# A change to a kernel

A Trainium2 kernel in Tile. Each change is traced through the code before it is run; then its result is given, and at the end why.

## The inputs

From the reference program:

~~~python
kernel_name = 'mk_conv_attn_hybrid_d4_conv_nchw96_a7a917'
~~~

The reference program's inputs, by name, type and shape:

~~~text
x: float32 [4, 96, 64, 64]
L0_conv_ln_g: float32 [2, 96]
L0_conv_ln_b: float32 [2, 96]
L0_conv_in_w: float32 [2, 96, 384]
L0_conv_conv_w: float32 [2, 192, 4]
L0_conv_conv_b: float32 [2, 192]
L0_conv_xproj_w: float32 [2, 192, 38]
L0_conv_dt_w: float32 [2, 6, 192]
L0_conv_dt_b: float32 [2, 192]
L0_conv_A_log: float32 [2, 192, 16]
L0_conv_Dp: float32 [2, 192]
L0_conv_out_w: float32 [2, 192, 96]
L0_conv_gp_w: float32 [96, 96]
L0_conv_gp_b: float32 [96]
L0_conv_fus_w: float32 [96, 192]
L0_conv_fus_b: float32 [96]
L0_conv_bn_g: float32 [96]
L0_conv_bn_b: float32 [96]
L1_conv_weight: float32 [96, 96, 96]
L1_conv_bias: float32 [96]
L1_conv_mask: float32 [96, 96, 96]
L2_attn_w1: float32 [192, 96]
L2_attn_bn1_gamma: float32 [192]
L2_attn_bn1_beta: float32 [192]
L2_attn_bn1_mean: float32 [192]
L2_attn_bn1_var: float32 [192]
L2_attn_r: float32 [192, 192]
L2_attn_i: float32 [192, 192]
L2_attn_rb: float32 [192]
L2_attn_ib: float32 [192]
L2_attn_w2: float32 [96, 192]
L2_attn_bn2_gamma: float32 [96]
L2_attn_bn2_beta: float32 [96]
L2_attn_bn2_mean: float32 [96]
L2_attn_bn2_var: float32 [96]
L2_ffn_W1: float32 [384, 96]
L2_ffn_b1: float32 [384]
L2_ffn_W2: float32 [96, 384]
L2_ffn_b2: float32 [96]
L3_attn_w1: float32 [192, 96]
L3_attn_bn1_gamma: float32 [192]
L3_attn_bn1_beta: float32 [192]
L3_attn_bn1_mean: float32 [192]
L3_attn_bn1_var: float32 [192]
L3_attn_r: float32 [192, 192]
L3_attn_i: float32 [192, 192]
L3_attn_rb: float32 [192]
L3_attn_ib: float32 [192]
L3_attn_w2: float32 [96, 192]
L3_attn_bn2_gamma: float32 [96]
L3_attn_bn2_beta: float32 [96]
L3_attn_bn2_mean: float32 [96]
L3_attn_bn2_var: float32 [96]
L3_ffn_W1: float32 [384, 96]
L3_ffn_b1: float32 [384]
L3_ffn_W2: float32 [96, 384]
L3_ffn_b2: float32 [96]
~~~

## The kernel

This version passes the check below. Parts that the changes do not touch are left out, as marked.

~~~python
import math
from contextlib import ExitStack
import concourse.bass as bass
import concourse.tile as tile
from concourse import mybir
from concourse.masks import make_identity
from concourse._compat import with_exitstack
F32 = mybir.dt.float32
F32R = mybir.dt.float32r
I32 = mybir.dt.int32
F16 = mybir.dt.float16
BF16 = mybir.dt.bfloat16
# ... lines 13 to 16 left out
PSUM = bass.MemoryType.PSUM
DRAM = bass.MemoryType.DRAM
B, C, L = 4, 96, 4096
HW = 64
NL = 2
DS = 16
DIN = 192
DTR = 6
TC = 512
NCH = L // TC
H = 192
NI, NJ = 128, 32
CT = C + 2
HID = 384
NHC = HID // 128
EPS = 1e-5
_V_LNG, _V_LNB = 0, 2
_V_GPB, _V_FUSB, _V_BNG, _V_BNB, _V_L1B = 4, 5, 6, 7, 8
_V_ATT = 9
_NV = _V_ATT + 2 * 8
def _load(nc, pool, src, shape, name, dtype=F32):
    t = pool.tile(shape, dtype, name=name, tag=name)
    nc.sync.dma_start(t, src)
    return t
# ... lines 41 to 70 stand in the diff
    nc.gpsimd.memset(mean1, 1.0 / C)
    sel = wp.tile([128, 4, 128], F32R, name="sel", tag="sel")
    nc.vector.tensor_copy(sel, selF)
    aneg = wp.tile([128, NL * 24], F32, name="aneg", tag="aneg")
    nc.scalar.activation(aneg, a_log, AF.Exp)
    nc.vector.tensor_scalar(aneg, aneg, -1.0, None, ALU.mult)
    p_w = ps_mm.tile([128, TC], F32, name="p_w", tag="mm")
    of_w = wp.tile([128, 2, C], F32, name="of_w", tag="of_w")
    for h in range(2):
        nc.tensor.matmul(p_w[:, h * C : (h + 1) * C], out_wT[:, h, :], fus_w, start=True, stop=True)
# ... lines 81 to 91 stand in the diff
        nc.vector.tensor_tensor(t, cw, ig[:, None, 0:DIN].to_broadcast([C + 1, 4, DIN]), ALU.mult)
        wk.append(t)
        t = wp.tile([C + 1, DIN], F32, name=f"wz{l}", tag=f"wz{l}")
        nc.vector.tensor_copy(t, ig[:, DIN:])
        wz.append(t)
    hst, hn_buf = {}, {}
    for l in range(NL):
        for pr in range(2):
            hst[pr, l] = wp.tile([128, 48], F32, name=f"hst{pr}_{l}", tag=f"hst{pr}_{l}")
            nc.gpsimd.memset(hst[pr, l], 0.0)
        for b in range(B):
            hn_buf[b, l] = wp.tile([C + 1, 3 + TC], F32, name=f"hn{b}_{l}", tag=f"hn{b}_{l}")
            nc.gpsimd.memset(hn_buf[b, l][:, 0:3], 0.0)
            nc.gpsimd.memset(hn_buf[b, l][C:, 3:], 1.0)
# ... lines 106 to 153 stand in the diff
        nc.vector.tensor_scalar(vh, ve, -0.5, None, ALU.mult)
        for _ in range(3):
            nc.gpsimd.tensor_tensor(a, r, r, ALU.mult)
# ... lines 157 to 171 stand in the diff
                    r[:, n * 4 + j : n * 4 + j + 1].to_broadcast([128, C]),
                    ident,
# ... lines 174 to 315 stand in the diff
        st = k * 16 + r * 4
        nc.scalar.copy(hst[pr, l][:, st : st + 4], hss[g][:, :, TC - 1])
    def reduce(g):
        unit, k, r, h = steps[2 * g]
        if r == 0:
            pys[unit, k] = ps_y.tile([128, TC], F32, name=f"py_{name(2 * g)}", tag="py")
        hc = hcs.pop(g)
        for i in range(4):
            nc.tensor.matmul(
                pys[unit, k][32 * i : 32 * i + 32], red[:, r, :], hc[:, i, :], start=(r == 0), stop=(r == 3)
# ... lines 326 to 406 stand in the diff
    r = pool.tile(shape, F32, name=f"{name}_r", tag="rs_r")
    nc.scalar.activation(r, ve, AF.Sqrt)
    nc.vector.reciprocal(r, r)
    a = pool.tile(shape, F32, name=f"{name}_a", tag="rs_a")
    nc.vector.tensor_tensor(a, r, r, ALU.mult)
    nc.vector.tensor_tensor(a, a, ve, ALU.mult)
    nc.vector.tensor_scalar(a, a, -0.5, 1.5, ALU.mult, ALU.add)
    nc.vector.tensor_tensor(r, r, a, ALU.mult)
    return r
_TURN = (56, 12, 41, 16, 19, 58, 70, 74, 11, 5, 77, 93, 66, 79, 22)
_QUAD = tuple((32 * u + s) % C for u in range(3) for s in (24, 11, 94, 4, 10))
_ORBITS = (
    ((1, 8), (3, 11), (6, 13)), ((3, 8), (3, 13), (8, 13)), ((0, 4), (5, 9), (10, 14)), ((0, 2), (5, 7), (10, 12)),
# ... lines 420 to 423 left out
NE = len(_EDGES)
NR = len(_TURN)
def _features(ctx, tc, io, w, fd, fstats, xstats, p2, tok):
    nc = tc.nc
    wp = ctx.enter_context(tc.tile_pool(name="nw", bufs=1))
    work = ctx.enter_context(tc.tile_pool(name="nwork", bufs=2))
    feat = ctx.enter_context(tc.tile_pool(name="nfeat", bufs=2))
    big = ctx.enter_context(tc.tile_pool(name="nbig", bufs=1))
    ps = ctx.enter_context(tc.tile_pool(name="nps", bufs=2, space=PSUM))
    ps_y = ctx.enter_context(tc.tile_pool(name="npsy", bufs=3, space=PSUM))
    ps_t = ctx.enter_context(tc.tile_pool(name="npst", bufs=2, space=PSUM))
# ... lines 435 to 438 left out
    def small(name, n=B):
        return work.tile([C, n], F32, name=name, tag=name)
    xmv = work.tile([C, B, 2], F32, name="xmv", tag="xmv")
    fmv = work.tile([C, B, 2], F32, name="fmv", tag="fmv")
    for b in range(B):
        nc.vector.bn_aggr(xmv[:, b, :], xstats[:, b])
        nc.vector.bn_aggr(fmv[:, b, :], fstats[:, b])
    p_g = ps.tile([C, B], F32, name="p_g", tag="ps")
    nc.tensor.matmul(p_g, gp_w, xmv[:, :, 0], start=True, stop=True)
    gp = small("gp")
    nc.scalar.activation(gp, p_g, AF.Relu, bias=vec[:, _V_GPB : _V_GPB + 1])
    p_c = ps.tile([C, B], F32, name="p_c", tag="ps")
    nc.tensor.matmul(p_c, fus_g, gp, start=True, stop=True)
    cb = small("cb")
    nc.vector.tensor_scalar(cb, p_c, vec[:, _V_FUSB : _V_FUSB + 1], None, ALU.add)
    mb = small("mb")
    nc.vector.tensor_tensor(mb, fmv[:, :, 0], cb, ALU.add)
    mu = small("mu", 1)
    nc.vector.tensor_reduce(mu, mb, AX.X, ALU.add)
    nc.vector.tensor_scalar(mu, mu, 1.0 / B, None, ALU.mult)
    dv = small("dv")
    nc.vector.tensor_scalar(dv, mb, mu, None, ALU.subtract)
    nc.vector.tensor_tensor(dv, dv, dv, ALU.mult)
    nc.vector.tensor_tensor(dv, dv, fmv[:, :, 1], ALU.add)
    var = small("var", 1)
    nc.vector.tensor_reduce(var, dv, AX.X, ALU.add)
    nc.vector.tensor_scalar(var, var, 1.0 / B, None, ALU.mult)
# ... lines 466 to 469 left out
    nc.vector.tensor_scalar(shf, cb, mu, scl, ALU.subtract, ALU.mult)
    nc.vector.tensor_scalar(shf, shf, vec[:, _V_BNB : _V_BNB + 1], None, ALU.add)
    wk = wp.tile([128, NE, C], F32, name="wk", tag="wk")
    bias = vec[:, _V_L1B : _V_L1B + 1]
    def weights():
        for k0 in range(0, NE, 10):
            n = min(10, NE - k0)
            ld = {}
            for m in ("bw1", "bm1", "bw2", "bm2"):
                ld[m] = work.tile([128, 10, C], F32, name=f"{m}_{k0}", tag="rows")
                nc.sync.dma_start(ld[m][:, :n, :], io[m][:, k0 : k0 + n, :])
                if m == "bm1":
                    nc.gpsimd.tensor_tensor(wk[:, k0 : k0 + n, :], ld["bw1"][:, :n], ld["bm1"][:, :n], ALU.mult)
                if m == "bm2":
                    nc.gpsimd.tensor_tensor(ld["bw2"][:, :n], ld["bw2"][:, :n], ld["bm2"][:, :n], ALU.mult)
                yield
            nc.gpsimd.tensor_tensor(wk[:, k0 : k0 + n, :], wk[:, k0 : k0 + n, :], ld["bw2"][:, :n], ALU.add)
# ... lines 487 to 490 left out
    def norms(b):
# ... lines 492 to 494 left out
        gst = work.tile([C, NCH, 6], F32, name=f"gst{b}", tag="gst")
        def fetch(ch):
            xt = work.tile([C, TC], F32, name=f"xr_{b}_{ch}", tag="xr", bufs=4)
            nc.sync.dma_start(xt, io["x"][b, :, ch * TC : (ch + 1) * TC])
            nc.sync.dma_start(f[:, ch * TC : (ch + 1) * TC], fd[b][:, ch * TC : (ch + 1) * TC])
            xts.append(xt)
        for ch in range(3):
            fetch(ch)
        yield
        for ch in range(NCH):
            fc = f[:, ch * TC : (ch + 1) * TC]
            nc.scalar.activation(fc, fc, AF.Identity, bias=shf[:, b : b + 1], scale=scl)
            if ch + 3 < NCH:
                fetch(ch + 3)
            yield
            nc.vector.tensor_tensor(fc, fc, xts[ch], ALU.add)
            yield
            nc.vector.bn_stats(gst[:, ch, :], fc)
        gmv = small(f"gmv{b}", 2)
        nc.vector.bn_aggr(gmv, gst)
        p_m = ps.tile([C, 1], F32, name=f"p_m{b}", tag="ps")
        nc.tensor.matmul(p_m, grp, gmv[:, 0:1], start=True, stop=True)
        gm = small(f"gm{b}", 1)
        nc.scalar.copy(gm, p_m)
        yield
        dd = small(f"dd{b}", 1)
        nc.vector.tensor_tensor(dd, gmv[:, 0:1], gm, ALU.subtract)
        nc.vector.scalar_tensor_tensor(dd, dd, dd, gmv[:, 1:2], ALU.mult, ALU.add)
        p_v = ps.tile([C, 1], F32, name=f"p_v{b}", tag="ps")
        nc.tensor.matmul(p_v, grp, dd, start=True, stop=True)
        yield
        gr = _rsqrt(nc, work, p_v, [C, 1], f"gn{b}")
# ... lines 527 to 530 left out
        yield
        NY = 16
        for y0 in range(0, HW, NY):
            ya, ye = y0 + 1 if y0 else 0, min(y0 + NY + 1, HW)
            nc.scalar.activation(gpad[:, ya + 1 : ye + 1, 1 : HW + 1], f3[:, ya:ye], AF.Identity, bias=gs, scale=gr)
            yield
            rows = work.tile([C, NY + 2, HW], F32, name=f"rows{b}_{y0}", tag="rows")
            g = gpad[:, y0 : y0 + NY + 2, :]
            nc.vector.tensor_tensor(rows, g[:, :, 0:HW], g[:, :, 1 : HW + 1], ALU.add)
            yield
            nc.vector.tensor_tensor(rows, rows, g[:, :, 2 : HW + 2], ALU.add)
            yield
            pt = work.tile([C, NY, HW], F32, name=f"pt{b}_{y0}", tag="pt")
            nc.vector.tensor_tensor(pt, rows[:, 0:NY, :], rows[:, 1 : NY + 1, :], ALU.add)
            yield
            nc.vector.tensor_tensor(pt, pt, rows[:, 2 : NY + 2, :], ALU.add)
# ... lines 547 to 550 left out
            yield
    def copies(b, q):
        got = []
        for r in range(NR):
            t = work.tile([128, TC], F32, name=f"cp_{b}_{q}_{r}", tag=f"cp{r}")
            cols = slice(q * TC, (q + 1) * TC)
            nc.sync.dma_start(t[0:C], p2[b][_TURN[r] : _TURN[r] + C, cols])
            nc.sync.dma_start(t[C:], p2[b][_QUAD[r] : _QUAD[r] + 32, cols])
            got.append(t)
        return got
    def to_tokens(b):
# ... lines 562 to 564 left out
        for j0 in range(0, NJ, 4):
# ... lines 566 to 568 left out
            nc.scalar.copy(tt[:, j0 : j0 + 4, 0:C], p_t)
            yield
        nc.sync.dma_start(tok[b], tt)
    def between(b):
        if b:
            yield from to_tokens(b - 1)
        if b + 1 < B:
            yield from norms(b + 1)
    with tc.manual_schedule():
        side = weights()
        for _ in norms(0):
            next(side, None)
        for _ in side:
# ... lines 582 to 584 left out
        for b in range(B):
            side = between(b)
            for q in range(NCH):
                cps, last = nxt, (b, q) == (B - 1, NCH - 1)
# ... lines 589 to 613 left out
        for _ in to_tokens(B - 1):
            pass
def _token_params(nc, wp, prep, ps, io, vec):
    ctr = _load(nc, prep, io["k_center"], [C, C], "tctr")
    prm = []
    for i in range(2):
# ... lines 620 to 641 left out
        at = _V_ATT + i * 8
# ... lines 643 to 661 left out
def _tokens(ctx, tc, io, w, prm, tok, out):
    nc = tc.nc
    wp = ctx.enter_context(tc.tile_pool(name="tw", bufs=1))
    slots = ctx.enter_context(tc.tile_pool(name="tslot", bufs=5))
    work = ctx.enter_context(tc.tile_pool(name="twork", bufs=2))
    ps_x = ctx.enter_context(tc.tile_pool(name="tpsx", bufs=3, space=PSUM))
    ps = ctx.enter_context(tc.tile_pool(name="tps", bufs=5, space=PSUM))
# ... lines 669 to 677 left out
    def slot(name, n=1):
        return slots.tile([128, SLOT], F32, name=name, tag="slot")
    def stats(u, t):
        st = work.tile([128, NJ, 6], F32, name=f"st_{u}", tag="st")
        for j in range(NJ):
            nc.vector.bn_stats(st[:, j, :], t[:, j, 0:C])
        def col(tag):
            return work.tile([128, NJ], F32, name=f"{tag}_{u}", tag=tag)
# ... lines 686 to 694 left out
    def attention(u, d, t):
# ... lines 696 to 698 left out
        for j0 in range(0, NJ, 4):
            p_t = ps.tile([C + 1, 4, 128], F32, name=f"plt_{u}_{j0}", tag="ps")
# ... lines 701 to 704 left out
            for j in range(0, 4, 2):
                p_h = ps.tile([128, 2, H], F32, name=f"ph_{u}_{j0}_{j}", tag="ps")
                for jj in range(2):
                    nc.tensor.matmul(p_h[:, jj, :], tT[:, j + jj, :], d["w1"], start=True, stop=True)
                for jj in range(2):
                    at = j0 + j + jj
# ... lines 711 to 717 left out
            p_a = ps.tile([128, 2, H], F32, name=f"pa_{u}_{j}", tag="ps")
# ... lines 719 to 722 left out
        for h in range(2):
            s = slot(f"a2{h}_{u}").rearrange("p (k h) -> p k h", h=C)
            nc.vector.transpose(s.rearrange("p k h -> p h k"), a1[:, :, h * C : (h + 1) * C].rearrange("p j h -> p h j"))
            a2.append(s)
        vs = slot(f"v_{u}").rearrange("p (k c) -> p k c", c=C)
        NM = 4
        for k0 in range(0, NJ, NM):
            zs = []
            for h in range(2):
# ... lines 732 to 734 left out
                parts = lambda a: a.rearrange("p (g n m) -> p g n m", n=2, m=32)
                px = p_x.rearrange("p k m -> p (k m)")
                x = work.tile([C, NM * 128], F32, name=f"cross_{u}_{k0}_{h}", tag="cross")
                xv, pv = parts(x), parts(px)
                nc.scalar.activation(xv[:, :, 0, :], pv[:, :, 1, :], AF.Identity, scale=d["nid"][h])
                nc.scalar.activation(xv[:, :, 1, :], pv[:, :, 0, :], AF.Identity, bias=d["ib"][h], scale=d["id"][h])
                z = work.tile([C, 2, NM * 128], F32, name=f"zz_{u}_{k0}_{h}", tag="zz", bufs=4)
                nc.vector.scalar_tensor_tensor(z[:, 0, :], px, d["rd"][h], x, ALU.mult, ALU.add)
                nc.vector.scalar_tensor_tensor(z[:, 1, :], px, d["rd"][h], x, ALU.mult, ALU.subtract)
                zr = z.rearrange("p a (g n m) -> p (a g) n m", n=2, m=32)[:, :, 0, :]
                z0, z1 = parts(z[:, 0, :]), parts(z[:, 1, :])
                nc.vector.tensor_scalar(zr, zr, d["rb"][h], 0.0, ALU.add, ALU.max)
                nc.vector.tensor_scalar(z0[:, :, 1, :], z0[:, :, 1, :], 0.0, None, ALU.max)
                nc.vector.tensor_scalar(z1[:, :, 1, :], z1[:, :, 1, :], 0.0, None, ALU.min)
                if k0 == 0:
                    nc.scalar.activation(z0[:, 0, :, 0], pv[:, 0, :, 0], AF.Relu, bias=d["rb"][h], scale=d["rd"][h])
                    nc.vector.memset(z1[:, 0, :, 0], 0.0)
                zs.append(z)
            for k in range(0, NM, 4):
                p_v = ps.tile([128, 4, C], F32, name=f"pv_{u}_{k0}_{k}", tag="ps")
                for kk in range(4):
                    cols = slice((k + kk) * 128, (k + kk + 1) * 128)
                    first = k0 + k + kk == 0
                    if first:
                        nc.tensor.matmul(p_v[:, kk, :], dc, d["sh2"], start=True, stop=False)
                    for n in range(2):
                        for h in range(2):
                            nc.tensor.matmul(
                                p_v[:, kk, :],
                                zs[h][:, n, cols],
                                d["w2"][:, h, :],
                                start=not first and n == 0 and h == 0,
                                stop=n == 1 and h == 1,
                            )
                nc.scalar.copy(vs[:, k0 + k : k0 + k + 4, :], p_v)
        gs = slot(f"g_{u}").rearrange("p (j c) -> p j c", c=C)
        for c0 in range(0, C, 16):
            p_g = ps.tile([128, NJ, 16], F32, name=f"pg_{u}_{c0}", tag="ps")
            for n, ks in ((1, slice(1, NJ)), (0, slice(0, 1))):
                nc.tensor.matmul(p_g[:, ks, :], ibd[:, n, :], vs[:, ks, c0 : c0 + 16], start=True, stop=True)
            nc.vector.transpose(gs[:, :, c0 : c0 + 16].rearrange("p j c -> p c j"), p_g.rearrange("p m c -> p c m"))
        for j0 in range(0, NJ, 4):
            p_o = ps.tile([128, 4, C], F32, name=f"poo_{u}_{j0}", tag="ps")
# ... lines 778 to 780 left out
            nc.vector.tensor_tensor(tj, p_o, tj, ALU.add)
    def ffn(u, d, t):
        m, v, r = stats(f"f{u}", t)
        q = work.tile([128, NJ, C], F8, name=f"lnq_{u}", tag="lnq", bufs=1)
        for j in range(NJ):
            nc.vector.tensor_scalar(
                q[:, j, :], t[:, j, 0:C], m[:, j : j + 1], r[:, j : j + 1], ALU.subtract, ALU.mult, saturate=False
            )
        q16 = slots.tile([128, NJ, C], BF16, name=f"q16_{u}", tag="q16", bufs=1)
        nc.scalar.copy(q16, q)
        for j0 in range(0, NJ, 4):
            p_t = ps.tile([C, 4, 128], BF16, name=f"pqt_{u}_{j0}", tag="ps")
# ... lines 793 to 797 left out
            for hc in range(NHC):
                p_f = ps.tile([128, 512], F32, name=f"pf1_{u}_{j0}_{hc}", tag="ps")
                nc.tensor.matmul(p_f, d["fw1"][:, hc * 128 : (hc + 1) * 128], qT, start=True, stop=True)
                y = work.tile([128, 512], F16, name=f"y16_{u}_{j0}_{hc}", tag="y16")
                nc.scalar.copy(y, p_f)
                nc.vector.tensor_scalar(r1[:, hc, :], y, d["fb1"][:, hc : hc + 1], 0.0, ALU.add, ALU.max)
            hq = work.tile([128, NHC, 512], F8, name=f"hq_{u}_{j0}", tag="hq")
            nc.vector.tensor_copy(hq, r1, saturate=False)
            p_o = ps.tile([128, 4, C], F32, name=f"pf2_{u}_{j0}", tag="ps")
            for j in range(4):
                for hc in range(NHC):
                    nc.tensor.matmul(
                        p_o[:, j, :], hq[:, hc, j * 128 : (j + 1) * 128], d["fw2"][:, hc, :], start=(hc == 0), stop=(hc == NHC - 1)
                    )
            o = work.tile([128, 4 * C], F16, name=f"o16_{u}_{j0}", tag="o16")
            nc.scalar.copy(o, p_o.rearrange("p j c -> p (j c)"))
            o2 = work.tile([128, 4, C], F16, name=f"o2_{u}_{j0}", tag="o2")
            nc.vector.tensor_tensor(o2.rearrange("p j c -> p (j c)"), o, d["fb2"], ALU.add)
            tj = t[:, j0 : j0 + 4, 0:C]
            nc.vector.tensor_tensor(tj, tj, o2, ALU.add)
    ts = {}
    def finish(b):
# ... lines 820 to 822 left out
        for j0 in range(0, NJ, 4):
            p_t = ps.tile([C, 4, 128], F32, name=f"pot_{b}_{j0}", tag="ps")
            for j in range(4):
                nc.tensor.transpose(p_t[:, j, :], t[:, j0 + j, 0:C], ident)
            nc.scalar.copy(ov[:, j0 : j0 + 4, :], p_t)
# ... lines 828 to 831 left out
    for b0 in range(0, B, 2):
# ... lines 833 to 835 left out
        for i in range(NL):
# ... lines 837 to 843 left out
def kernel_body(ctx: ExitStack, tc: tile.TileContext, io, out):
    nc = tc.nc
    cp = ctx.enter_context(tc.tile_pool(name="common", bufs=1))
    dp = ctx.enter_context(tc.tile_pool(name="scratch", bufs=1, space=DRAM))
    w = _shared(nc, cp, io)
    p2 = [dp.tile([2 * C, L], F32, name=f"p2_{b}", tag=f"p2_{b}") for b in range(B)]
    tok = [dp.tile([128, NJ, CT], F32, name=f"tok_{b}", tag=f"tok_{b}") for b in range(B)]
    fd = [dp.tile([C, L], F32, name=f"fd_{b}", tag=f"fd_{b}") for b in range(B)]
    with tc.tile_pool(name="stats", bufs=1) as fp:
        fstats = fp.tile([C, B, NCH, 6], F32, name="fstats", tag="fstats")
        xstats = fp.tile([C, B, NCH, 6], F32, name="xstats", tag="xstats")
        with ExitStack() as c:
            _mamba(c, tc, io, w, fd, fstats, xstats)
        with tc.tile_pool(name="tprm", bufs=1) as wp:
            with ExitStack() as c:
                prep = c.enter_context(tc.tile_pool(name="tprep", bufs=1))
                ps = c.enter_context(tc.tile_pool(name="tpps", bufs=1, space=PSUM))
                _features(c, tc, io, w, fd, fstats, xstats, p2, tok)
                prm = _token_params(nc, wp, prep, ps, io, w["vec"])
# ... lines 863 to 872 left out
def _layout(np, x):
    f = lambda a: np.ascontiguousarray(a)
    g = lambda n: np.asarray(x[n])
    io = {}
    io["x"] = f(g("x").reshape(B, C, L))
    vec = np.zeros((C, _NV), np.float32)
    vec[:, _V_LNG : _V_LNG + 2] = g("L0_conv_ln_g").T
    vec[:, _V_LNB : _V_LNB + 2] = g("L0_conv_ln_b").T
    for at, n in ((_V_GPB, "gp_b"), (_V_FUSB, "fus_b"), (_V_BNG, "bn_g"), (_V_BNB, "bn_b")):
        vec[:, at] = g("L0_conv_" + n)
    vec[:, _V_L1B] = g("L1_conv_bias")
    for i in range(2):
        p = f"L{2 + i}_attn_"
        cols = [np.diagonal(g(p + "r")), np.diagonal(g(p + "i")), g(p + "rb"), g(p + "ib")]
        for k, c in enumerate(cols):
            at = _V_ATT + i * 8 + k * 2
            vec[:, at : at + 2] = c.reshape(2, C).T
    io["vec"] = vec
    io["in_w"] = f(g("L0_conv_in_w"))
    split = lambda a, ax: [np.take(a, np.arange(128), ax), np.take(a, np.r_[128:DIN, 128:DIN], ax)]
    xw = g("L0_conv_xproj_w")
    xw = np.concatenate([xw[:, :, :DTR], np.zeros((NL, DIN, 32 - DTR), np.float32), xw[:, :, DTR:]], axis=2)
    io["xp"] = f(np.stack(split(xw, 1), axis=1))
    dw = g("L0_conv_dt_w")
    io["dt_w"] = np.zeros((NL, 128, 256), np.float32)
    for n in range(2):
# ... lines 899 to 905 stand in the diff
    io["conv_w"] = f(np.broadcast_to(g("L0_conv_conv_w").transpose(0, 2, 1)[:, None], (NL, C + 1, 4, DIN)))
    pv = [split(g("L0_conv_" + n), 1) for n in ("conv_b", "dt_b", "Dp")]
    io["pvec"] = f(np.stack([np.stack(x, axis=1) for x in pv], axis=1).transpose(3, 0, 1, 2).reshape(128, NL * 6))
    io["fus_wT"] = f(g("L0_conv_fus_w").T)
    io["gp_wT"] = f(g("L0_conv_gp_w").T)
    row = lambda r: np.r_[(_TURN[r] + np.arange(C)) % C, (_QUAD[r] + np.arange(32)) % C]
    pairs = np.stack([np.stack([row(e[0]), row(e[1])], axis=1) for e in _EDGES], axis=1)
    flat = np.sort(pairs.reshape(-1, 2), axis=1)
    _, first = np.unique(flat[:, 0] * C + flat[:, 1], return_index=True)
    assert len(first) == C * (C + 1) // 2
    once = np.zeros(len(flat), np.float32)
    once[first] = 1.0
    c, d, once = pairs[:, :, 0], pairs[:, :, 1], once.reshape(pairs.shape[:2])
# ... lines 919 to 921 left out
        io[n + "2"] = f(np.where((once * (c != d))[:, :, None] > 0, a[:, d, c].transpose(1, 2, 0), 0))
    both = lambda n: [g(f"L{2 + i}_{n}") for i in range(2)]
    io["w1T"] = np.zeros((2, C + 1, H), np.float32)
    io["w1T"][:, :C] = np.stack([a.T for a in both("attn_w1")])
    io["w2T"] = f(np.stack([a.T for a in both("attn_w2")]))
    for n, rows in (("bn1", C + 1), ("bn2", C)):
        v = np.stack([np.stack(both(f"attn_{n}_{k}")) for k in ("gamma", "beta", "mean", "var")], axis=1)
        io[n] = f(np.broadcast_to(v[:, None], (2, rows) + v.shape[1:]))
    io["fw1T"] = f(np.stack([a.T for a in both("ffn_W1")]))
    io["fw2T"] = f(np.stack([a.T for a in both("ffn_W2")]))
    io["fb1"] = f(np.stack([a.reshape(NHC, 128).T for a in both("ffn_b1")]))
    io["fb2"] = f(np.stack([np.broadcast_to(np.tile(a, 4), (128, 4 * C)) for a in both("ffn_b2")]))
# ... lines 934 to 945 stand in the diff
    grp = np.kron(np.eye(C // 3), np.full((3, 3), 1.0 / 3.0))
    k["k_group"] = grp.astype(np.float32)
    i = np.arange(NI)
    j = np.arange(NJ)
    m = np.arange(32)
    root = math.sqrt(L)
    f = np.zeros((NI, NJ, 4, 32))
    for q, k1 in ((0, m), (2, 32 + m)):
        th = 2.0 * np.pi / L * ((NJ * i[:, None, None] + j[None, :, None]) * k1 % L)
        f[:, :, q], f[:, :, q + 1] = np.cos(th), -np.sin(th)
    f[:, :, 1, 0] = (1.0 - 2.0 * (i % 2))[:, None]
    f = f.reshape(NI, NJ, 128)
# ... lines 958 to 966 left out
    zero = np.zeros((NJ, 16))
    first = np.block([[np.cos(th), zero, im0, zero], [zero, np.cos(half), zero, -np.sin(half)]])
    two = lambda a, b: np.block([[a, np.zeros((64, 64))], [np.zeros((64, 64)), b]]) / root
    k["k_bd"] = np.concatenate([two(first, whole), two(whole, whole)], axis=1)
    k["k_ibd"] = np.concatenate([two(first, whole).T, two(whole, whole).T], axis=1)
    dc = np.zeros((1, 128))
    dc[0, 0] = root
    k["k_dc"] = dc
    return {n: np.ascontiguousarray(a, np.float32) for n, a in k.items()}
def kernel(**inputs):
# ... lines 977 to 981 left out
    io = {n[3:]: nc.dram_tensor(n, a.shape, F32, kind="ExternalInput").ap() for n, a in arrays.items()}
    out = nc.dram_tensor("out", (B, C, L), F32, kind="ExternalOutput").ap()
# ... lines 984 to 986 left out
    return r.results[0]["out"].reshape(B, C, HW, HW)
~~~

## The check

Each version is built for the chip and then run in the instruction-level simulator with its race detector on. The run must end, and the outputs must be finite and agree with the reference within bounds. A version can fail by a data race, a semaphore race, a deadlock, NaN or inf, wrong values, a read of memory that it has not written, or a refusal by the build. The simulator fills memory that was never written with NaN and refuses most reads of bytes that still belong to an earlier tile. Tile gives a tile its slot at its first write; tiles of one tag take their slots in the order in which the code first writes them, while other ready work may be reordered; a deadlock over slots is found when the kernel is built.

## Change 1, to the kernel above

~~~diff
--- before.py
+++ after.py
@@ -41,30 +41,31 @@
 def _mamba(ctx, tc, io, w, fd, fstats, xstats):
     nc = tc.nc
     wp = ctx.enter_context(tc.tile_pool(name="mw", bufs=1))
-    work = ctx.enter_context(tc.tile_pool(name="mwork", bufs=2))
+    work = ctx.enter_context(tc.tile_pool(name="mwork", bufs=1))
     scan = ctx.enter_context(tc.tile_pool(name="mscan", bufs=2))
     dp = ctx.enter_context(tc.tile_pool(name="mdram", bufs=2, space=DRAM))
     ps_mm = ctx.enter_context(tc.tile_pool(name="mps", bufs=1, space=PSUM))
-    ps_dl = ctx.enter_context(tc.tile_pool(name="mpsdl", bufs=2, space=PSUM))
-    ps_du = ctx.enter_context(tc.tile_pool(name="mpsdu", bufs=1, space=PSUM))
+    ps_q = ctx.enter_context(tc.tile_pool(name="mpsq", bufs=3, space=PSUM))
     ps_y = ctx.enter_context(tc.tile_pool(name="mpsy", bufs=1, space=PSUM))
     vec, ident = w["vec"], w["ident"]
-    def stage(name, shape, tag, at, size):
+    def stage(name, shape, tag, at, size, bufs):
         n = math.prod(shape[1:])
-        t = scan.tile([128, size, TC], F32, name=name, tag=tag).rearrange("p a m -> p (a m)")[: shape[0], at : at + n]
+        t = scan.tile([128, size, TC], F32, name=name, tag=tag, bufs=bufs).rearrange("p a m -> p (a m)")
+        t = t[: shape[0], at : at + n]
         return t.rearrange("p (a m) -> p a m", a=shape[1]) if len(shape) == 3 else t
+    A, HS, HC = ("a", 0, 2, 5), ("hs", 0, 4, 2), ("hc", 0, 4, 2)
     def staged(src, name, *where):
         t = stage(name, *where)
         nc.sync.dma_start(t, src)
         return t
     pv = _load(nc, wp, io["pvec"], [128, NL * 6], "pvec")
-    a_log = staged(io["a_log"], "a_log", [128, NL * 24], "dbx", 0, 2)
+    a_log = staged(io["a_log"], "a_log", [128, NL * 24], *A)
     xp = _load(nc, wp, io["xp"].rearrange("l h c m -> c l h m"), [128, NL, 2, 64], "xp")
     dt_w = _load(nc, wp, io["dt_w"].rearrange("l r d -> r l d"), [128, NL, 256], "dt_w")
     out_w = _load(nc, wp, io["out_w"].rearrange("h c m -> c h m"), [128, 2, C], "out_w")
     fus_w = _load(nc, wp, io["fus_wT"][0:C, :], [C, C], "fus_w")
-    out_wT = staged(io["out_wT"], "out_wT", [C, 2, 128], "hc", 0, 4)
-    selF = staged(io["k_sel"].rearrange("c (j m) -> c j m", j=4), "selF", [128, 4, 128], "dbx", 0, 2)
+    out_wT = staged(io["out_wT"], "out_wT", [C, 2, 128], *HC)
+    selF = staged(io["k_sel"].rearrange("c (j m) -> c j m", j=4), "selF", [128, 4, 128], *A)
     red = _load(nc, wp, io["k_red"].rearrange("c (j m) -> c j m", j=4), [128, 4, 32], "red")
     ctr = _load(nc, wp, io["k_center"], [C, C], "ctr")
     mean1 = wp.tile([C, 1], F32, name="mean1", tag="mean1")
@@ -81,11 +82,11 @@
     nc.scalar.copy(of_w.rearrange("p h c -> p (h c)"), p_w[:, 0 : 2 * C])
     wk, wz = [], []
     for l in range(NL):
-        iw = staged(io["in_w"][l], f"iw{l}", [C, 2 * DIN], "hs", 0, 4)
-        cw = staged(io["conv_w"][l], f"cw{l}", [C + 1, 4, DIN], "hc", 0, 4)
+        iw = staged(io["in_w"][l], f"iw{l}", [C, 2 * DIN], *HS)
+        cw = staged(io["conv_w"][l], f"cw{l}", [C + 1, 4, DIN], *HC)
         p_b = ps_mm.tile([128, TC], F32, name=f"p_b{l}", tag="mm")
         nc.tensor.matmul(p_b[C : C + 1, 0 : 2 * DIN], vec[:, _V_LNB + l : _V_LNB + l + 1], iw, start=True, stop=True)
-        ig = stage(f"ig{l}", [C + 1, 2 * DIN], "dbx", 0, 2)
+        ig = stage(f"ig{l}", [C + 1, 2 * DIN], *A)
         nc.vector.tensor_scalar(ig[:C], iw, vec[:, _V_LNG + l : _V_LNG + l + 1], None, ALU.mult)
         nc.scalar.copy(ig[C:], p_b[C : C + 1, 0 : 2 * DIN])
         t = wp.tile([C + 1, 4, DIN], F32, name=f"wk{l}", tag=f"wk{l}")
@@ -106,48 +107,58 @@
     def col(l, n, k):
         at = l * 6 + n * 2 + (k == 2)
         return pv[:, at : at + 1]
-    def mm(u, shape=None):
-        return ps_mm.tile(shape or [128, TC], F32, name=f"mm_{u}", tag="mm")
+    units = []
+    for ch in range(NCH + 1):
+        units += [(ch, 0, 0)] * (ch < NCH) + [(ch - 1, 1, 1)] * (ch > 0)
+        units += [(ch, 0, 1), (ch, 1, 0)] * (ch < NCH)
+    late = [n for n, (ch, l, pr) in enumerate(units) if l and units.index((ch, 0, pr)) > n - 3]
+    steps = [(unit, k, r, h) for unit in units for k in range(3) for r in range(4) for h in range(2)]
+    NS = 24
     seq, made, ys = {}, {}, {}
-    def load(ch):
-        for b in range(B):
-            xt = work.tile([C, TC], F32, name=f"x_{b}_{ch}", tag=f"x{b}", bufs=1)
-            nc.sync.dma_start(xt, io["x"][b, :, ch * TC : (ch + 1) * TC])
-            seq[b, ch, 0] = xt
-    def front(unit):
+    pqs, das, dbs, hss, hcs, pys = {}, {}, {}, {}, {}, {}
+    def tag(unit):
+        return "_".join(map(str, unit))
+    def mm(nm, unit, shape=None):
+        return ps_mm.tile(shape or [128, TC], F32, name=f"mm_{nm}{tag(unit)}", tag="mm")
+    def tl(nm, unit, shape, dtype=F32, bufs=1, to=None):
+        return work.tile(shape, dtype, name=f"{nm}_{tag(unit)}", tag=to or nm, bufs=bufs)
+    def load(unit):
         ch, l, pr = unit
-        u = f"{ch}_{l}_{pr}"
+        if l == 0:
+            for b in (2 * pr, 2 * pr + 1):
+                xt = work.tile([C, TC], F32, name=f"x_{b}_{ch}", tag=f"x{b}")
+                nc.sync.dma_start(xt, io["x"][b, :, ch * TC : (ch + 1) * TC])
+                seq[b, ch, 0] = xt
+    def norm(unit):
+        ch, l, pr = unit
         bs = (2 * pr, 2 * pr + 1)
-        def tl(tag, shape=None, dtype=F32, bufs=None):
-            kw = {} if bufs is None else {"bufs": bufs}
-            return work.tile(shape or [128, TC], dtype, name=f"{tag}_{u}", tag=tag, **kw)
-        if l == 0 and pr == 0:
-            load(ch)
-            yield "AB"
-            yield "AB"
-        xc, sqs = {}, []
+        xc, sqs, ps = {}, {}, {}
+        def centred(n):
+            xc[n] = tl(f"xc{n}", unit, [C, TC])
+            nc.scalar.copy(xc[n], ps[n])
+            sqs[n] = tl(f"sq{n}", unit, [C, TC])
+            nc.scalar.activation(sqs[n], xc[n], AF.Square)
         for n, b in enumerate(bs):
-            p = mm(f"xc{n}{u}", [C, TC])
-            nc.tensor.matmul(p, ctr, seq[b, ch, l], start=True, stop=True)
-            xc[b] = tl(f"xc{n}", [C, TC], bufs=1)
-            nc.scalar.copy(xc[b], p)
-            sq = tl("sq", [C, TC])
-            nc.scalar.activation(sq, xc[b], AF.Square)
-            sqs.append(sq)
-            yield "AB"
+            if n:
+                centred(0)
+            ps[n] = mm(f"xc{n}", unit, [C, TC])
+            nc.tensor.matmul(ps[n], ctr, seq[b, ch, l], start=True, stop=True)
+            yield
             if l == 0:
                 nc.vector.bn_stats(xstats[:, b, ch, :], seq[b, ch, 0])
-        p_v = mm(f"v{u}", [128, 3, 8])
+        centred(1)
+        yield
+        p_v = mm("v", unit, [128, 3, 8])
         for n in range(2):
             for j in range(4):
                 nc.tensor.matmul(
                     p_v[:, 0, n * 4 + j : n * 4 + j + 1], sqs[n][:, j * 128 : (j + 1) * 128], mean1, start=True, stop=True
                 )
-        yield "AB"
+        yield
         ve, it = p_v[:, 1, :], p_v[:, 2, :].bitcast(I32)
-        r = tl("r", [128, 8])
-        vh = tl("vh", [128, 8])
-        a = tl("ra", [128, 8])
+        r = tl("r", unit, [128, 8])
+        vh = tl("vh", unit, [128, 8])
+        a = tl("ra", unit, [128, 8])
         nc.vector.tensor_scalar(ve, p_v[:, 0, :], EPS, None, ALU.add)
         nc.vector.tensor_single_scalar(it, ve.bitcast(I32), 1, op=ALU.logical_shift_right)
         nc.vector.tensor_scalar(r.bitcast(I32), it, -1.0, float(0x5F3759DF), ALU.mult, ALU.add)
@@ -157,15 +168,14 @@
             nc.gpsimd.tensor_tensor(a, a, vh, ALU.mult)
             nc.gpsimd.tensor_scalar(a, a, 1.5, None, ALU.add)
             nc.gpsimd.tensor_tensor(r, r, a, ALU.mult)
-        for n, b in enumerate(bs):
-            if ch:
+        if ch:
+            for b in bs:
                 hn = hn_buf[b, l]
                 nc.scalar.copy(hn[:, 0:3], hn[:, TC:])
-        yield "B"
-        yield "B"
-        yield "B"
+        yield
+        yield
         for n, b in enumerate(bs):
-            p = mm(f"r{n}{u}", [C, TC])
+            p = mm(f"r{n}", unit, [C, TC])
             for j in range(4):
                 nc.tensor.matmul(
                     p[:, j * 128 : (j + 1) * 128],
@@ -174,142 +184,171 @@
                     start=True,
                     stop=True,
                 )
-            yield "A"
-            nc.vector.tensor_tensor(hn_buf[b, l][:C, 3:], p, xc[b], ALU.mult)
-            yield "B" if n == 0 else "A"
-        def taps(p, weights, k, offs, fl):
-            for t, off in offs:
+            yield
+            nc.vector.tensor_tensor(hn_buf[b, l][:C, 3:], p, xc[n], ALU.mult)
+        yield
+    def front(unit):
+        ch, l, pr = unit
+        bs = (2 * pr, 2 * pr + 1)
+        for j in range(6):
+            k = j % 3
+            p = mm(f"i{j}", unit)
+            taps = [(wk[l][:, t, :], t) for t in range(4)] if j < 3 else [(wz[l], 3)]
+            for t, (wt, off) in enumerate(taps):
                 cols = slice(off, off + TC)
-                wt = weights[:, t, :] if t is not None else weights
-                f = dict(start=fl[0] and t == offs[0][0], stop=fl[1] and t == offs[-1][0])
+                f = dict(start=t == 0, stop=t + 1 == len(taps))
                 if k < 2:
                     nc.tensor.matmul(p, wt[:, 0:128], hn_buf[bs[k], l][:, cols], **f)
                 else:
                     for n in range(2):
                         nc.tensor.matmul(p[64 * n : 64 * n + 64], wt[:, 128:DIN], hn_buf[bs[n], l][:, cols], **f)
-        xcv, zs = [], []
-        for k in range(3):
-            p = mm(f"cv{k}{u}")
-            taps(p, wk[l], k, [(0, 0), (1, 1)], (True, False))
-            yield "B"
-            taps(p, wk[l], k, [(2, 2), (3, 3)], (False, True))
-            t = tl(f"xcv{k}")
-            nc.scalar.activation(t, p, AF.Silu, bias=col(l, 0, k))
-            xcv.append(t)
-            yield "A"
-        p = mm(f"dbl{u}")
+                yield
+            if j == 0:
+                xz = tl("xz", unit, [128, 6, TC], bufs=2)
+            if j < 3:
+                nc.scalar.activation(xz[:, j, :], p, AF.Identity, bias=col(l, 0, k))
+            else:
+                nc.scalar.copy(xz[:, j, :], p)
+        nc.scalar.activation(xz, xz, AF.Silu)
+        yield
+        yield
+        p = mm("dbl", unit)
         for n in range(2):
-            nc.tensor.matmul(p[64 * n : 64 * n + 64], xp[:, l, 0, :], xcv[n], start=True, stop=False)
+            nc.tensor.matmul(p[64 * n : 64 * n + 64], xp[:, l, 0, :], xz[:, n, :], start=True, stop=False)
+        yield
         for n in range(2):
             rows = slice(64 * n, 64 * n + 64)
-            nc.tensor.matmul(p[rows], xp[rows, l, 1, :], xcv[2][rows], start=False, stop=True)
-        dbl = tl("dbl")
+            nc.tensor.matmul(p[rows], xp[rows, l, 1, :], xz[rows, 2, :], start=False, stop=True)
+        yield
+        dbl = tl("dbl", unit, [128, TC])
         nc.scalar.copy(dbl, p)
         bb, cc = [], []
         for n in range(2):
-            dd = dp.tile([2, DS, TC], F32, name=f"dd{n}_{u}", tag=f"dd{n}")
+            dd = dp.tile([2, DS, TC], F32, name=f"dd{n}_{tag(unit)}", tag=f"dd{n}")
             nc.sync.dma_start(dd.rearrange("a s t -> (a s) t"), dbl[64 * n + 32 : 64 * n + 64])
             for at, nm, got in ((0, "bb", bb), (1, "cc", cc)):
-                t = tl(f"{nm}{n}")
-                nc.sync.dma_start(t, dd[at][None].to_broadcast([8, DS, TC]))
+                t = tl(f"{nm}{n}", unit, [128, TC], bufs=2)
+                nc.sync.dma_start(t, dd[at][:, None].to_broadcast([DS, 8, TC]))
                 got.append(t)
-        yield "B"
+        yield
+        dl = tl("dl", unit, [128, 3, TC])
         for k in range(3):
-            p = mm(f"z{k}{u}")
-            taps(p, wz[l], k, [(None, 3)], (True, True))
-            t = tl(f"zs{k}")
-            nc.scalar.activation(t, p, AF.Silu)
-            zs.append(t)
-            yield "B"
-        parts = []
-        for k in range(3):
-            p = mm(f"d{k}{u}")
+            p = mm(f"d{k}", unit)
             if k < 2:
                 rows = slice(64 * k, 64 * k + DTR)
                 nc.tensor.matmul(p, dt_w[rows, l, 0:128], dbl[rows], start=True, stop=True)
             else:
                 nc.tensor.matmul(p, dt_w[:, l, 128:256], dbl, start=True, stop=True)
-            dl = tl("dl")
-            _softplus(nc, tl, dl, p, col(l, 1, k))
-            yield "A"
-            dh = tl("dh", dtype=F32R, bufs=4)
-            nc.scalar.copy(dh, dl)
-            du = tl("du", bufs=1)
-            nc.gpsimd.tensor_tensor(du, dl, xcv[k], ALU.mult)
-            lo = tl("dlo", dtype=F32R, bufs=4)
-            nc.gpsimd.tensor_tensor(lo, dl, dh.bitcast(F32), ALU.subtract)
-            dr = tl("dr", bufs=1)
-            for n in range(2):
-                nc.sync.dma_start(dr[64 * n : 64 * n + 64], du[64 - 64 * n : 128 - 64 * n])
-            parts.append([dh, lo, dr])
+            yield
+            nc.scalar.activation(dl[:, k, :], p, AF.Identity, bias=col(l, 1, k))
+        _softplus(nc, work, dl)
+        dd = dp.tile([2, 32, 3, 2, TC], F32, name=f"ddl_{tag(unit)}", tag="ddl")
+        for q in range(4):
+            nc.sync.dma_start(dd[q // 2, :, :, q % 2, :], dl[32 * q : 32 * q + 32])
+        made[unit] = [xz, bb, cc, dd]
+        yield
+        us = []
+        for k in range(3):
+            du = tl(f"du{k}", unit, [128, TC], to="du", bufs=2)
+            nc.gpsimd.tensor_tensor(du, dl[:, k, :], xz[:, k, :], ALU.mult)
+            if k < 2:
+                ddu = dp.tile([32, TC], F32, name=f"ddu{k}_{tag(unit)}", tag=f"ddu{k}")
+                nc.sync.dma_start(ddu, du[96:128])
+                us.append([ddu])
+            else:
+                us.append([None])
             if k:
-                split_u(parts[k - 1], tl)
-            yield "B"
-        yield "A"
-        split_u(parts[2], tl)
-        made[unit] = (xcv, zs, bb, cc, parts)
-    def split_u(part, tl):
-        dr = part.pop()
-        uh = tl("uh", dtype=F32R, bufs=4)
-        nc.scalar.copy(uh, dr)
-        ul = tl("ulo", dtype=F32R, bufs=4)
-        nc.gpsimd.tensor_tensor(ul, dr, uh.bitcast(F32), ALU.subtract)
-        part += [uh, ul]
+                split(us[k - 1], last, k - 1, unit)
+            last = du
+            yield
+        split(us[2], last, 2, unit)
+        made[unit].append(us)
+        yield
+    def split(u, du, k, unit):
+        uh = tl(f"uh{k}", unit, [128, TC], F32R, to="uh", bufs=4)
+        nc.scalar.copy(uh, du)
+        ul = tl(f"ul{k}", unit, [128, TC], F32R, to="ulo", bufs=4)
+        nc.gpsimd.tensor_tensor(ul, du, uh.bitcast(F32), ALU.subtract)
+        u += [uh, ul]
     def tail(unit):
         ch, l, pr = unit
-        u = f"{ch}_{l}_{pr}"
         cols = slice(ch * TC, (ch + 1) * TC)
         for n in range(2):
             b = 2 * pr + n
             rows = slice(64 * n, 64 * n + 64)
-            ow = out_w if l + 1 < NL else of_w
-            p = mm(f"o{n}{u}", [C, TC])
+            ow = of_w if l + 1 == NL else out_w
+            p = mm(f"o{n}", unit, [C, TC])
             nc.tensor.matmul(p, ow[:, 0, :], ys[unit, n], start=True, stop=False)
+            yield
             nc.tensor.matmul(p, ow[rows, 1, :], ys[unit, 2][rows], start=False, stop=l + 1 < NL)
+            yield
             if l + 1 < NL:
-                yield "AB"
-                s = work.tile([C, TC], F32, name=f"s_{u}_{n}", tag=f"s{b}", bufs=1)
+                s = work.tile([C, TC], F32, name=f"s_{tag(unit)}_{n}", tag=f"s{b}")
                 nc.vector.tensor_tensor(s, p, seq[b, ch, l], ALU.add)
                 seq[b, ch, l + 1] = s
             else:
                 nc.tensor.matmul(p, fus_w, seq[b, ch, l], start=False, stop=True)
-                ft = work.tile([C, TC], F32, name=f"ft_{u}_{n}", tag="ft", bufs=1)
+                yield
+                ft = work.tile([C, TC], F32, name=f"ft_{tag(unit)}_{n}", tag="ft")
                 nc.scalar.copy(ft, p)
                 nc.sync.dma_start(fd[b][:, cols], ft)
-                yield "AB"
+                yield
                 nc.vector.bn_stats(fstats[:, b, ch, :], ft)
-            yield "AB"
-    units = [(ch, l, pr) for ch in range(NCH) for l in range(NL) for pr in range(2)]
-    steps = [(unit, k, r, h) for unit in units for k in range(3) for r in range(4) for h in range(2)]
-    NS = 24
-    pd, hss, hcs, pys = {}, {}, {}, {}
+        yield
     def name(s):
+        unit, k, r, h = steps[s]
+        return f"{tag(unit)}_{k}_{r}_{h}"
+    def apart(s):
+        return steps[s][1] < 2 and steps[s][3] == 1
+    def acol(s, i):
         (ch, l, pr), k, r, h = steps[s]
-        return f"{ch}_{l}_{pr}_{k}_{r}_{h}"
-    def broadcasts(s):
+        g = 4 * (2 * h + i) + r
+        g = l * 24 + (g if k < 2 else 16 + g % 8)
+        return aneg[:, g : g + 1]
+    def copies(s):
         unit, k, r, h = steps[s]
-        dh, dlo, uh, ulo = made[unit][4][k]
-        p_dl = ps_dl.tile([128, 2, TC], F32, name=f"pdl_{name(s)}", tag="pdl")
-        p_du = ps_du.tile([128, 2, TC], F32, name=f"pdu_{name(s)}", tag="pdu")
+        das[s] = scan.tile([128, 2, TC], F32, name=f"a_{name(s)}", tag="a", bufs=5)
+        src = made[unit][3][h, 8 * r : 8 * r + 8, k].rearrange("c i t -> c (i t)")
+        nc.sync.dma_start(das[s].rearrange("p i t -> p (i t)"), src[None].to_broadcast([DS, 8, 2 * TC]))
+        if apart(s):
+            dbs[s] = scan.tile([128, TC], F32, name=f"db_{name(s)}", tag="db", bufs=3)
+            nc.sync.dma_start(dbs[s], made[unit][4][k][0][8 * r : 8 * r + 8][None].to_broadcast([DS, 8, TC]))
+    def ahead(s):
+        unit, k, r, h = steps[s]
+        pq = ps_q.tile([128, 2, TC], F32, name=f"pq_{name(s)}", tag="pq")
+        pqs[s] = pq
+        one = apart(s)
         for first in (True, False):
-            for p, src, turn in ((p_dl, dh if first else dlo, 0), (p_du, uh if first else ulo, 2)):
-                for i in (0, 1):
-                    q = (2 * h + i + turn) % 4
-                    rows = slice(32 * q, 32 * q + 32)
-                    nc.tensor.matmul(p[:, i, :], sel[rows, r, :], src[rows], start=first, stop=not first)
-        pd[s] = (p_dl, p_du)
-    def exps(s):
-        (ch, l, pr), k, r, h = steps[s]
-        p_dl = pd[s][0]
+            for i in (0,) if one else (0, 1):
+                q = 2 * h + i
+                rows = slice(32 * q, 32 * q + 32)
+                src = made[unit][4][k][1 if first else 2]
+                nc.tensor.matmul(pq[:, i, :], sel[rows, r, :], src[rows], start=first, stop=not first)
         for i in (0, 1):
-            g = 4 * (2 * h + i) + r
-            ga = l * 24 + (g if k < 2 else 16 + g % 8)
-            nc.scalar.activation(p_dl[:, i, :], p_dl[:, i, :], AF.Exp, scale=aneg[:, ga : ga + 1])
-    def scan1(s, i, dbx):
-        (ch, l, pr), k, r, h = steps[s]
-        st = k * 16 + r * 4 + 2 * h + i
-        nc.vector.tensor_tensor_scan(
-            hss[s // 2][:, 2 * h + i, :], pd[s][0][:, i, :], dbx[:, i, :], hst[pr, l][:, st : st + 1], ALU.mult, ALU.add
+            to = pq if one and i else das[s]
+            nc.scalar.activation(to[:, i, :], das[s][:, i, :], AF.Exp, scale=acol(s, i))
+        if one:
+            nc.gpsimd.tensor_tensor(dbs[s], dbs[s], made[unit][1][k], ALU.mult)
+    def scans(s):
+        unit, k, r, h = steps[s]
+        (ch, l, pr), g = unit, s // 2
+        if h == 0:
+            hss[g] = scan.tile([128, 4, TC], F32, name=f"hs_{name(s)}", tag="hs")
+            hcs[g] = scan.tile([128, 4, TC], F32, name=f"hc_{name(s)}", tag="hc")
+        pq, a = pqs.pop(s), das.pop(s)
+        bb, cc = made[unit][1:3]
+        at = k if k < 2 else h
+        n = 1 if apart(s) else 2
+        nc.vector.tensor_tensor(pq[:, 0:n, :], pq[:, 0:n, :], bb[at][:, None, :].to_broadcast([128, n, TC]), ALU.mult)
+        for i in (0, 1):
+            st = k * 16 + r * 4 + 2 * h + i
+            d0, d1 = (pq[:, 1, :], dbs.pop(s)) if i == n else (a[:, i, :], pq[:, i, :])
+            nc.vector.tensor_tensor_scan(
+                hss[g][:, 2 * h + i, :], d0, d1, hst[pr, l][:, st : st + 1], ALU.mult, ALU.add
+            )
+        sl = slice(2 * h, 2 * h + 2)
+        nc.gpsimd.tensor_tensor(
+            hcs[g][:, sl, :], hss[g][:, sl, :], cc[at][:, None, :].to_broadcast([128, 2, TC]), ALU.mult
         )
     def states(g):
         (ch, l, pr), k, r, h = steps[2 * g]
@@ -326,81 +365,74 @@
             )
     def gate(g):
         unit, k, r, h = steps[2 * g]
-        xcv, zs = made[unit][0:2]
-        y = work.tile([128, TC], F32, name=f"y{k}_{name(2 * g)}", tag=f"y{k}", bufs=1)
-        nc.vector.scalar_tensor_tensor(y, xcv[k], col(unit[1], 2, k), pys.pop((unit, k)), ALU.mult, ALU.add)
-        nc.gpsimd.tensor_tensor(y, y, zs[k], ALU.mult)
+        xz = made[unit][0]
+        y = work.tile([128, TC], F32, name=f"y{k}_{name(2 * g)}", tag=f"y{k}")
+        nc.vector.scalar_tensor_tensor(y, xz[:, k, :], col(unit[1], 2, k), pys.pop((unit, k)), ALU.mult, ALU.add)
+        nc.gpsimd.tensor_tensor(y, y, xz[:, 3 + k, :], ALU.mult)
         ys[unit, k] = y
     class Side:
         def __init__(self):
-            self.work = []
-        def add(self, gen):
-            self.work.append([gen, "AB"])
-        def slot(self, kind):
-            if self.work and kind in self.work[0][1]:
-                ask = next(self.work[0][0], None)
-                if ask is None:
-                    self.work.pop(0)
+            self.now, self.aside = [], []
+        def slot(self, aside=False):
+            for q in ((self.aside, self.now) if aside else (self.now, self.aside)):
+                while q:
+                    if next(q[0], self) is not self:
+                        return
+                    q.pop(0)
+        def drain(self):
+            while self.now or self.aside:
+                self.slot(True)
+    side = Side()
+    n_steps = len(steps)
+    with tc.manual_schedule():
+        for n in (0, 1):
+            load(units[n])
+        side.now = [norm(units[0]), front(units[0])]
+        side.drain()
+        for s in range(4):
+            copies(s)
+        for s in range(2):
+            ahead(s)
+        for s in range(n_steps + NS):
+            n, at = divmod(s, NS)
+            live = s < n_steps
+            if not live and at > 3 and not (side.now or side.aside):
+                break
+            if at == 0:
+                if n + 1 < len(units) and n + 1 not in late:
+                    side.now += ([norm(units[n + 1])] if n == 0 else []) + [front(units[n + 1])]
+            if at in (12, 14) and n + 2 < len(units) and n + 2 not in late:
+                if at == 12:
+                    load(units[n + 2])
                 else:
-                    self.work[0][1] = ask
-        def drain(self):
-            for gen, _ in self.work:
-                for _ in gen:
-                    pass
-            self.work = []
-    side = Side()
-    with tc.manual_schedule():
-        side.add(front(units[0]))
-        side.drain()
-        broadcasts(0)
-        exps(0)
-        for s in range(len(steps) + NS):
-            n, at = divmod(s, NS)
-            live = s < len(steps)
-            if not live and not side.work and at > 6:
-                break
+                    side.now.append(norm(units[n + 2]))
+            if at == 3 and n:
+                if n + 1 in late:
+                    side.now = [tail(units[n - 1]), norm(units[n + 1]), front(units[n + 1])] + side.now
+                else:
+                    side.aside.append(tail(units[n - 1]))
             if live:
-                unit, k, r, h = steps[s]
-                bb, cc = made[unit][2:4]
-                dbx = scan.tile([128, 2, TC], F32, name=f"dbx_{name(s)}", tag="dbx")
-                bsrc = bb[k] if k < 2 else bb[h]
-                nc.vector.tensor_tensor(dbx, pd[s][1], bsrc[:, None, :].to_broadcast([128, 2, TC]), ALU.mult)
-            if s % 2 == 0 and 0 < s <= len(steps):
+                scans(s)
+            if s + 2 < n_steps:
+                while len(made[steps[s + 2][0]]) < 5:
+                    side.slot()
+                ahead(s + 2)
+            if live and s + 4 < n_steps:
+                while len(made.get(steps[s + 4][0], ())) < (5 if apart(s + 4) else 4):
+                    side.slot()
+                copies(s + 4)
+            if s % 2 == 0 and 0 < s <= n_steps:
                 states(s // 2 - 1)
-            if at == 0 and n + 1 < len(units) and units[n + 1][1] == 0:
-                side.add(front(units[n + 1]))
-            if at == 4:
-                if n:
-                    side.work.insert(0, [tail(units[n - 1]), "AB"])
-                if n + 1 < len(units) and units[n + 1][1]:
-                    side.add(front(units[n + 1]))
+            if s % 2 == 1 and 2 < s <= n_steps + 1:
+                reduce(s // 2 - 1)
+            if s % 8 == 2 and 2 < s <= n_steps + 2:
+                gate(s // 2 - 2)
+            side.slot(at % 2 == 1)
+            side.slot()
             if at == NS - 1:
                 side.drain()
-            side.slot("A")
-            if s + 1 < len(steps):
-                broadcasts(s + 1)
-            if live:
-                if h == 0:
-                    hss[s // 2] = scan.tile([128, 4, TC], F32, name=f"hs_{name(s)}", tag="hs")
-                scan1(s, 0, dbx)
-            if s + 1 < len(steps):
-                exps(s + 1)
-            if live:
-                scan1(s, 1, dbx)
-                if h == 0:
-                    hcs[s // 2] = scan.tile([128, 4, TC], F32, name=f"hc_{name(s)}", tag="hc")
-                csrc = cc[k] if k < 2 else cc[h]
-                sl = slice(2 * h, 2 * h + 2)
-                nc.gpsimd.tensor_tensor(
-                    hcs[s // 2][:, sl, :], hss[s // 2][:, sl, :], csrc[:, None, :].to_broadcast([128, 2, TC]), ALU.mult
-                )
-            side.slot("B")
-            if s % 2 == 0 and 0 < s <= len(steps):
-                reduce(s // 2 - 1)
-            if s % 8 == 1 and 8 < s <= len(steps) + 1:
-                gate(s // 2 - 1)
-def _softplus(nc, tl, out, p, bias):
-    nc.scalar.activation(out, p, AF.Softplus, bias=bias)
+def _softplus(nc, pool, t):
+    nc.scalar.activation(t, t, AF.Softplus)
 def _rsqrt(nc, pool, var, shape, name):
     ve = pool.tile(shape, F32, name=f"{name}_ve", tag="rs_ve")
     nc.vector.tensor_scalar(ve, var, EPS, None, ALU.add)
@@ -899,7 +931,7 @@
         io["dt_w"][:, 64 * n : 64 * n + DTR, 0:128] = dw[:, :, :128]
         io["dt_w"][:, 64 * n : 64 * n + DTR, 128 + 64 * n : 192 + 64 * n] = dw[:, :, 128:]
     al = g("L0_conv_A_log").reshape(NL, 24, 8, DS)
-    io["a_log"] = f(al.transpose(2, 3, 0, 1).reshape(128, NL * 24))
+    io["a_log"] = f(al.transpose(3, 2, 0, 1).reshape(128, NL * 24))
     ow = g("L0_conv_out_w")
     io["out_w"] = f(np.stack(split(ow[0], 0)))
     io["out_wT"] = f(np.stack(split(ow[1].T, 1), axis=1))
@@ -934,12 +966,12 @@
     return io
 def _constants(np):
     k = {}
-    sel = np.zeros((4, 32, 4, 8, DS), np.float32)
-    red = np.zeros((8, DS, 4, 32), np.float32)
+    sel = np.zeros((4, 32, 4, DS, 8), np.float32)
+    red = np.zeros((DS, 8, 4, 32), np.float32)
     for j in range(4):
         for d in range(8):
-            sel[:, 8 * j + d, j, d, :] = 1.0
-            red[d, :, j, 8 * j + d] = 1.0
+            sel[:, 8 * j + d, j, :, d] = 1.0
+            red[:, d, j, 8 * j + d] = 1.0
     k["k_sel"] = sel.reshape(128, 4 * 128)
     k["k_red"] = red.reshape(128, 4 * 32)
     k["k_center"] = np.eye(C) - 1.0 / C
~~~

### Trace

1. The hunks, in order.
 - Pools: `mwork` goes to bufs=1. `mpsdl`/`mpsdu` become `mpsq` bufs=3 (tag "pq"). `stage` takes bufs, and the staging tags become "a", "hs", "hc".
 - Weights: staging for `ig` is moved.
 - Units: new order `units`, `late`. `front` is split into `load`, `norm` and `front`. "mm" stays at one buffer.
 - `front`: `xz` [128,6,TC] replaces xcv/zs. dl goes to DRAM "ddl" and part of du to "ddu". `split` makes uh/ulo.
 - `tail`: yields are added with p open.
 - Steps: `copies`, `ahead` and `scans` replace `broadcasts`, `exps` and `scan1`.
 - `gate` reads xz. `Side` holds two queues, `now` and `aside`. The main loop is new.
 - `_softplus` runs in place. a_log, sel and red change from (8,DS) to (DS,8).

2. PSUM space. "mm" is 1 bank, "pq" is 3 x 4 KiB = 6 banks, "py" is 1. The sum is 8 of 8, so it fits.

3. SBUF space per partition.
 - scan: a 5x4, db 3x2, hs 2x8, hc 2x8 = 58 KiB.
 - work: x 8, xc/sq 8, xz 24, dbl 2, bb/cc 16, dl 6, du 4, uh 8, ulo 8, s 8, ft 2, y 6 = 100 KiB.
 - mw is about 33 KiB, of which hn is 16.
 - The total is near 193 KiB, against roughly 208 usable by the Trainium skill's SBUF page. The margin is wide.

4. Layout. Does partition p still mean one (state, channel) pair everywhere? `sel[:, 8 * j + d, j, :, d]`, `red[:, d, j, ...]` and `transpose(3, 2, 0, 1)` all make p = 8·state + channel. `dd[at][:, None].to_broadcast([DS, 8, TC])` repeats each state over 8 channels, and `src[None].to_broadcast([DS, 8, 2 * TC])` repeats 8 channels over 16 states. Both agree.
 - For k<2, h=1: i=0 uses q=2 rows 64–95 by PE. i=1 uses `du[96:128]` through `ddu`, which is q=3.
 - For k=2, q//2 = h picks the batch, matching `bb[h]`.
 - The values agree.

5. Legality. In `scans`, `pq * bb` has one PSUM input. The scan takes d0/d1 from one PSUM and one SBUF tile. GpSimd touches dbs, bb, hss and hcs, all SBUF. ScalarE writes exp into `pq[:, 1, :]`, fp32, and the bank of i=1 has no matmul when `one` holds. All of it is allowed.

6. Unit order. units = 0:(0,0,0), 1:(0,0,1), 2:(0,1,0), 3:(1,0,0), 4:(0,1,1), 5:(1,0,1), 6:(1,1,0) ... 31:(7,1,1). `late`: n=2 (0 > -1) and n=31 (29 > 28); for n=4, 1 > 1 is false. So late = [2, 31]. Is `seq[b, 0, 1]` there for norm(4) at n=2, at=14? tail(1) joins `aside` at at=3 and has odd slots 3, 5, 7, 9, 11. Its second s is emitted on the fifth resume. In order.

7. Step tags. `copies(s + 4)` follows `scans(s)`, so "a" never holds more than 5 live tiles. `ahead(s + 2)` leaves 3 "pq" tiles. hs[g-2] was last read by `states` at s=2g-2, and hc[g-2] by `reduce` at 2g-1, before g's first write at s=2g or its multiply. "py": gate(3) comes at s=10 and reduce(4) starts at s=11. All close.

8. Unit tags. xz (2 buffers): the third tile's first write is the `AF.Identity` on the fifth resume of front, at=2. The gate that last reads xz of unit n-1 stands earlier in that same iteration. uh (4 buffers): split2 of n+1 reuses (n, k=1), whose last `ahead(15)` is emitted at at=13. The 28th resume is the second slot of at=13 at the earliest, after that `ahead`. Tight, but ordered. x and s tiles are replaced only after the tail that reads them has drained.

9. "mm" has one slot and two queues now draw on it. Can `tail` open a tile while `front` has one open? In `front`, `p = mm(f"i{j}", unit)` is followed by a `yield` after each tap; the read `nc.scalar.activation(xz[:, j, :], p, ...)` comes only after the last one. `tail` also yields between `start=True` and its read of p.

10. By hand at n=2. drain at the end of n=1 empties both queues. at=0 puts front(3) in `now`; n+1 = 3 is not late.
 - at=0: two resumes, i0 taps 0 and 1.
 - at=1: `slot(True)` finds `aside` empty and falls to `now`: tap 2. The second slot: tap 3.
 - at=2: fifth resume reads i0 into xz, opens i1, tap 0. Sixth: i1 tap 1.
 - at=3: `n + 1 in late` is false, so `side.aside.append(tail(units[n - 1]))`. `slot(True)` takes `aside` first and emits `p = mm("o0", unit)` with its first matmul.
 
 i1 has two taps and its read still to be emitted.

11. Does anything release the slot? The "mm" slot frees only after every accessor of i1: taps 2 and 3 and the ScalarE read. Those are emitted after o0's first matmul, taps 2 and 3 on the same TensorE. If `tc.manual_schedule()` keeps emission order, TensorE stands at o0 waiting for a release that needs matmuls behind it. The Trainium skill's tensor page says MATMULs start and complete in program order, with only LDWEIGHTS pulled ahead, so the engine cannot escape by itself. Nothing printed guards the slot: `Side.slot` keeps no owner of "mm".

12. Could the scheduler escape at build? If taps 2 and 3 of i1, which are ready, were lifted over o0, o0 would no longer wait for matmuls behind it. The loop is written for a hand-set order inside `manual_schedule`, whose rule is not printed. The before version avoids this meeting: its tail is inserted at at=4 and runs to its end ahead of front, and there front(0,0,1) stands at its third `yield "B"` with p_v already used. So that version never tests an interleave of open "mm" tiles.

13. Other places. The while loops over `made` always have the front in `now`, so Python does not spin. At the tail end, n=32 at=3 adds tail(31), and the break comes only after both queues are empty.

14. Weighing. Values, space and the other tags hold up. The one-slot "mm" tag is opened by tail while front holds it, on every unit after the first few. With emission order kept, that is a cycle at build. The remaining doubt is whether manual scheduling lets ready matmuls pass. The forecast is a deadlock over the "mm" slot.

Verdict before the run: it deadlocks (chance of passing: 36 in 100).

### Result

The version deadlocked.

~~~text
DeadlockException: Deadlock detected!
Tile mm_o00_0_1_1640 (needed by I-1641, InstMatmult from kernel.py::281) is waiting for a slot of tag 'mm' of pool 'mps' (bufs=1); all of that tag's slots are held by mm_i11_0_0_1618.
Tile a_0_1_0_1_1_1_1715 (needed by I-1716, InstDMACopy from kernel.py::312) is waiting for a slot of tag 'a' of pool 'mscan' (bufs=5); all of that tag's slots are held by a_0_1_0_0_3_0_1610, a_0_1_0_0_3_1_1631, a_0_1_0_1_0_0_1656, a_0_1_0_1_0_1_1674, a_0_1_0_1_1_0_1698.
If the tiles on a line above must be live at the same time, raise bufs= for their tag or give some of them another tag.
  line 1016, in kernel: with tile.TileContext(nc) as tc:
~~~

## Trying a fix

Steps 9 to 11 found this fault: `mm_o00_0_1_1640` is `tail(units[1])` from `aside`, and `mm_i11_0_0_1618` is front(3) in `now`, holding the single 'mm' buffer. The 'a' line follows: the stalled `ahead` matmuls withhold `scans`. One queue must own "mm", with tail first.

~~~diff
--- before.py
+++ after.py
@@ -399,7 +399,6 @@
             if not live and at > 3 and not (side.now or side.aside):
                 break
-            if at == 0:
-                if n + 1 < len(units) and n + 1 not in late:
-                    side.now += ([norm(units[n + 1])] if n == 0 else []) + [front(units[n + 1])]
+            if s == 0:
+                side.now += [norm(units[1]), front(units[1])]
             if at in (12, 14) and n + 2 < len(units) and n + 2 not in late:
                 if at == 12:
@@ -408,8 +407,9 @@
                     side.now.append(norm(units[n + 2]))
             if at == 3 and n:
+                side.now.append(tail(units[n - 1]))
                 if n + 1 in late:
-                    side.now = [tail(units[n - 1]), norm(units[n + 1]), front(units[n + 1])] + side.now
-                else:
-                    side.aside.append(tail(units[n - 1]))
+                    side.now.append(norm(units[n + 1]))
+                if n + 1 < len(units):
+                    side.now.append(front(units[n + 1]))
             if live:
                 scans(s)
~~~

Each drain leaves `now` empty, so from at=3 tail, front and norm run one after another and every "mm" tile is read before the next opens. Tail's y reads end by at=5, before `gate` rewrites y0 at at=10; alternate slots would have put o1 of a layer-1 tail at at=11, behind a blocked `reduce`. Front starts later, but the `while` loops over `made` force it. Values never run are the remaining risk. Chance of passing: 83 in 100.

The patched version passed the check.

The run confirms that the build ends and the values agree; the patched version was not run on a chip. The patch cures the fault with more order than needed: "One queue must own "mm"" is too strong, since switching only while no "mm" tile is open would also do. It gives up `front`'s start at at=0 and its interleaving with `tail`. `aside` stays, now unused. The forecast's y0 clash is not in the code: `ys[unit, n]` gives y0 to o0 alone, and that matmul is emitted at at=3. o1 reads y1 and y2, which `gate` rewrites at at=18 and at at=2 of the next unit, so with alternate slots an o1 at at=11 would not have stood behind a `reduce` blocked over y0.

## Why change 1 failed

With one buffer and the emission order kept, the uses that a tile still needs must not stand behind the next tile's first write on the same engine, or behind work that waits for that write; taps 2 and 3 of i1 stood behind o0's first matmul on TensorE. Under `manual_schedule` ready matmuls were not lifted past one that waits for the slot. Before the change one list held the generators: the tail, inserted at its head, ran to its end, and where it overtook a front, that front had no "mm" tile with a read outstanding.

On a chip. The build stops while the instructions are being ordered, so no program exists and nothing reaches a chip.

The trace in hindsight. The forecast was right. Steps 9 to 11 decided it.

Step 13 holds for the loops over `made`: one first waits for unit n+1 at at=20, and that front joins `now` at at=0 or, where `late` holds it back, at at=3.

Step 14 is false in "on every unit after the first few": at n=30 the late branch, for units[31], puts tail, norm and front in one queue, in sequence, and at n=31 no front is left to meet the tail.

Step 12's open doubt, whether ready matmuls may pass under `manual_schedule`, is settled for this case: they did not. Step 12 is false in naming front(0,0,1) of the before version: that front runs at n=0, where `if n:` inserts no tail. The first tail put ahead of a front under way comes at n=3, where front(1,0,0) stands at its second `yield "B"`, with p_v also used.

Steps 7 and 8 count no y tile; by the code none clashes in change 1, where a tail's read of y0 is emitted at at=3, before the rewrite at at=10, and its read of y1 by at=11, before the rewrite at at=18.

To carry over. When generators that share a one-buffer tag are split over queues that can switch at any yield, check at each yield whether a tile of that tag is open with uses still to be emitted, and whether another queue can then emit the next tile's first write ahead of them.
